# A change to a kernel

A Trainium2 kernel in raw Bass. Each change is traced through the code before it is run; then its result is given, and at the end why.

## The inputs

From the reference program:

~~~python
kernel_name = 'mk_seq_postln_d4_jaxref_r8_9b6edc'
~~~

The reference program's inputs, by name, type and shape:

~~~text
L0_attn_hidden_states: float32 [2, 512, 512]
L0_attn_w_qkv: float32 [768, 512]
L0_attn_b_qkv: float32 [768]
L0_attn_w_dense: float32 [512, 512]
L0_attn_b_dense: float32 [512]
L0_ffn_Wq: float32 [64, 512]
L0_ffn_Wr: float32 [48, 64]
L0_ffn_aux_keys: float32 [128, 64]
L0_ffn_aux_values: float32 [128, 512]
L0_ffn_Wvd: float32 [32, 512]
L0_ffn_Wvu: float32 [512, 32]
L0_ffn_Wu1: float32 [128, 512]
L0_ffn_bu1: float32 [128]
L0_ffn_Wu2: float32 [1, 128]
L0_ffn_bu2: float32 [1]
L0_ffn_gate_w1: float32 []
L0_ffn_gate_bias: float32 []
L0_ffn_log_rel: float32 [128]
L1_attn_Wq: float32 [4096, 512]
L1_attn_Wk: float32 [1024, 512]
L1_attn_Wv: float32 [1024, 512]
L1_attn_Wo: float32 [512, 4096]
L1_ffn_Wg: float32 [1376, 512]
L1_ffn_Wu: float32 [1376, 512]
L1_ffn_Wd: float32 [512, 1376]
L1_ffn_ag: float32 [1376]
L1_ffn_au: float32 [1376]
L1_ffn_ad: float32 [512]
L2_attn_Wq: float32 [512, 512]
L2_attn_bq: float32 [512]
L2_attn_Wk: float32 [512, 512]
L2_attn_bk: float32 [512]
L2_attn_Wv: float32 [512, 512]
L2_attn_bv: float32 [512]
L2_attn_Wo: float32 [512, 512]
L2_attn_bo: float32 [512]
L2_ffn_gate_w: float32 [8, 512]
L2_ffn_base_w: float32 [512, 512]
L2_ffn_base_b: float32 [512]
L2_ffn_lora_A: float32 [8, 16, 512]
L2_ffn_lora_B: float32 [8, 512, 16]
L3_attn_wq: float32 [512, 512]
L3_attn_wk: float32 [512, 128]
L3_attn_wv: float32 [512, 128]
L3_attn_wo: float32 [512, 512]
L3_ffn_w1q: float32 [1376, 128]
L3_ffn_a1: float32 [2, 512]
L3_ffn_b1: float32 [1376, 2]
L3_ffn_w3q: float32 [1376, 128]
L3_ffn_a3: float32 [2, 512]
L3_ffn_b3: float32 [1376, 2]
L3_ffn_w2q: float32 [512, 344]
L3_ffn_a2: float32 [2, 1376]
L3_ffn_b2: float32 [512, 2]
~~~

## The kernel

This version passes the check below. Parts that the changes do not touch are left out, as marked.

~~~python
from contextlib import ExitStack
import numpy as np
import concourse.bass as bass
from concourse import mybir
F32 = mybir.dt.float32
BF16 = mybir.dt.bfloat16
F32R = mybir.dt.float32r
U32 = mybir.dt.uint32
ALU = mybir.AluOpType
ACT = mybir.ActivationFunctionType
AX = mybir.AxisListType
P = 128
NB = 2
T = 512
NT = T // P
D = 512
NC = D // P
# ... lines 18 to 27 left out
L1H, L1KV, L1D, GQ = 32, 8, 128, 4
M1 = 11
# ... lines 30 to 32 left out
    def __init__(self, sem, name, per=0):
        self.sem, self.name, self.per, self.total = sem, name, per, 0
    def at(self, n):
        return Signal.batch * self.per + n
# ... lines 37 to 47 left out
        self.whole, self.sem, self.before = whole, whole.sem, before
    def at(self, n):
        return self.before + n
class Steps:
    def __init__(self, eng, sig):
        self.eng, self.sig, self.n = eng, sig, 0
    def done(self, ins):
        self.n += 1
        ins.then_inc(self.sig.sem, 1)
        return self.n
    def wait(self, n=None):
        self.eng.wait_ge(self.sig.sem, self.n if n is None else n)
# ... lines 60 to 62 left out
def build(nc, d, out):
# ... lines 64 to 68 left out
    def sb(name, shape, dt=F32, where=None):
        return (where or ctx).enter_context(nc.sbuf_tensor(name, shape, dt))
    with ctx:
        PS = ctx.enter_context(nc.psum_tensor("PS", [P, 8, 512], F32))
        XBB = sb("XBB", [P, NB, NT, D])
        XTT = sb("XTT", [P, NB, NC, T])
# ... lines 75 to 83 left out
        S = sb("S", [P, 2, D])
# ... lines 85 to 117 left out
            def tensor(self, pe):
                pass
            def scalar(self, act):
                pass
# ... lines 122 to 127 left out
        class Tail(Stage):
# ... lines 129 to 145 left out
            def turn(self, pe, u, ps):
                pe.wait_ge(self.s_x.sem, self.s_x.at(u + 1))
                for c in range(NC):
                    x = pe.transpose(ps[:, c * P:(c + 1) * P], self.XB[:, u, c * P:(c + 1) * P], ident[:, :])
                x.then_inc(self.s_tp.sem, 1)
            def tensor(self, pe):
                for t in range(NT + 2):
                    if t < NT and self.y:
                        if t >= 2 and not self.banks:
                            pe.wait_ge(self.s_v.sem, self.s_v.at(t - 1))
                        self.y(pe, t, PS[:, self.y_bank(t), :]).then_inc(self.s_y.sem, 1)
                    if t >= 2 and not self.last:
                        if t >= 4:
                            pe.wait_ge(self.s_t.sem, self.s_t.at(t - 3))
                        self.turn(pe, t - 2, PS[:, self.t_bank(t), :])
# ... lines 161 to 187 left out
            def finish(self, dve, u):
                dve.wait_ge(self.s_r.sem, self.s_r.at(u + 1))
                src = S[:, u % 2, :] if self.y or self.y_done else self.XB[:, u, :]
                dve.tensor_scalar(self.XB[:, u, :], src, mv[:, u % 2, 0:1], rstd[:, u % 2, :],
                                  ALU.subtract, ALU.mult).then_inc(self.s_x.sem, 1)
# ... lines 193 to 208 left out
            def take(self, act, t, ps):
                act.wait_ge(self.s_tp.sem, self.s_tp.at(t + 1))
                act.copy(self.XT[:, :, t * P:(t + 1) * P], ps.rearrange("p (c q) -> p c q", c=NC))\
                   .then_inc(self.s_t.sem, 1)
            def scalar(self, act):
                for t in range(0 if self.last else NT):
                    self.take(act, t, PS[:, self.t_bank(t), :])
        L1 = ExitStack()
# ... lines 217 to 225 stand in the diff
        qT = sb("qT", [P, 3, T], F32, L1)
        RA = sb("RA", [P, 2, T], F32, L1)
        RB = sb("RB", [P, 2, T], F32, L1)
        PR = sb("PR", [P, 2, SCOLS], F32, L1)
        PRT = sb("PRT", [P, 2, NT, T], F32, L1)
        OTH = sb("OTH", [P, GQ, T], F32R, L1)
        OTL = sb("OTL", [P, GQ, T], F32R, L1)
        NX = sb("NX", [P, 2, NT], F32, L1)
        SM = sb("SM", [P, 2, NT], F32, L1)
        RCP = sb("RCP", [P, 2, NT], F32, L1)
        Wo1H = sb("Wo1H", [P, GQ, D], F32R, L1)
        Wo1L = sb("Wo1L", [P, GQ, D], F32R, L1)
        L1.close()
# ... lines 239 to 266 left out
        AUX = 6
# ... lines 268 to 272 left out
        class Attention16(Stage):
            def __init__(self, W, Wo, nkv, scale, loaded, cols=None, vbias=None, rope=False, bo=None,
                         bias_loaded=None):
                self.W, self.Wo, self.scale, self.loaded, self.bias_loaded = W, Wo, scale, loaded, bias_loaded
                self.nkv, self.rep, self.wide = nkv, NH // nkv, nkv == NH
                self.cols, self.vbias, self.rope, self.bo = cols, vbias, rope, bo
                self.slots = 24 if self.wide else 32
                self.VA = V_all if self.wide else V_few
                one = [(0, "k", 0), (0, "q", 0), (0, "k", 1), (0, "q", 1), (0, "k", 2), (0, "q", 2), (0, "k", 3),
# ... lines 282 to 288 stand in the diff
                self.out_step = 11 if self.wide else 10
                M, V = len(self.chunks), NB * NT if self.wide else NB
                events = dict(
                    ones_loaded=16, proj_psum=M, v_psum=V, v_ready=V,
                    pads_ready=2, turned=M if rope else 0, rotated=M if rope else 0, hi_ready=M, rest_ready=M,
                    mid_ready=M, lo_ready=M, rows0_loaded=96 * len(range(0, M, 3)),
                    rows1_loaded=96 * len(range(1, M, 3)), rows2_loaded=96 * len(range(2, M, 3)),
# ... lines 296 to 298 left out
                    biased=NB * NT if bo is not None else 0)
                self.on = {k: s16[k].claim(n) for k, n in events.items()}
                self.on["taken"] = self.on["turned" if rope else "rest_ready"]
                self.tails = [Tail(b, self.y_tile, banks=True, biased=self.on["biased"] if bo is not None else None)
# ... lines 303 to 317 left out
            def bias(self, m, p=slice(0, P)):
# ... lines 319 to 321 left out
            def bank(self, m):
                return self.banks[m] if m < self.each else AUX
            def project(self, pe, m, c):
                on = self.on
                b, kind, i = self.chunks[m]
                at = P * i + (D if kind == "k" else 0)
                if c == 0 and m >= 6 and self.bank(m) == AUX:
                    pe.wait_ge(*self.aux)
                if c == 0 and m < 8 and self.wide and m in (4, 5):
# ... lines 331 to 336 stand in the diff
                        pe.wait_ge(S_xT[b].sem, 16)
                x = pe.matmul(PS[:, self.bank(m), :], self.W[:, c, at:at + P], XTT[:, b, c, :],
                              start=(c == 0), stop=(c == NC - 1))
                if c == NC - 1:
                    x.then_inc(s16["proj_psum"].sem, 1)
                    if self.bank(m) == AUX:
                        self.aux = on["taken"].sem, on["taken"].at(m + 1)
            def project_v(self, pe, b, t, c):
                on, n = self.on, self.nkv * HD
                at = D + n
                bank = AUX if b else 4 + t if self.wide else 7
                if b and c == 0 and (self.wide or t == 0):
                    pe.wait_ge(*self.aux)
                ps = PS[:, bank, :] if self.wide else PS[:, bank, t * P:(t + 1) * P]
                x = pe.matmul(ps, XTT[:, b, c, t * P:(t + 1) * P], self.W[:, c, at:at + n],
                              start=(c == 0), stop=(c == NC - 1))
                if c == NC - 1 and (self.wide or t == NT - 1):
                    x.then_inc(s16["v_psum"].sem, 1)
                    if bank == AUX:
                        self.aux = on["v_ready"].sem, on["v_ready"].at(NT * b + t + 1 if self.wide else b + 1)
            def scores(self, pe, G, a):
# ... lines 358 to 361 left out
                elif self.wide:
                    pe.wait_ge(on["taken"].sem, on["taken"].at(2 * u + 2))
                else:
                    pe.wait_ge(on["taken"].sem, on["taken"].at(u + 2))
# ... lines 366 to 389 left out
            def scoresT(self, pe, s, k):
# ... lines 391 to 393 left out
                elif self.wide:
                    pe.wait_ge(on["taken"].sem, on["taken"].at(n + 5))
                elif n == 0:
                    pe.wait_ge(on["taken"].sem, on["taken"].at(4))
# ... lines 398 to 413 left out
            def pv(self, pe, G, part):
                on, b = self.on, G // GROUPS
                if part == 0 and G == 0:
                    pe.wait_ge(on["pads_ready"].sem, on["pads_ready"].at(2))
                    if self.wide:
                        pe.wait_ge(on["taken"].sem, on["taken"].at(8))
# ... lines 420 to 453 left out
            def aside(self, pe, s, k):
                if self.wide and s == 0:
                    if k < 4:
                        self.project(pe, 6, k)
                    elif 5 <= k < 9:
                        self.project(pe, 7, k - 5)
                first = 1 if self.wide else 6
                if s in self.late and first <= k < first + NC:
                    self.project(pe, self.late[s], k - first)
# ... lines 463 to 470 left out
                if 0 <= t < NT and k >= 7:
                    for c in ((0,), (1,), (2, 3))[k - 7]:
                        if c == 0:
                            pe.wait_ge(*self.aux)
                        x = self.out_part(pe, 0, t, c, AUX)
# ... lines 476 to 478 left out
            def turn_first(self, pe, t):
                pe.wait_ge(*self.aux)
                self.tails[0].turn(pe, t, PS[:, AUX, :])
                self.aux = self.tails[0].s_t.sem, self.tails[0].s_t.at(t + 1)
# ... lines 483 to 489 stand in the diff
                    for t in range(NT):
                        for c in range(NC):
                            self.project_v(pe, 0, t, c)
                    for c in range(NC):
                        self.project(pe, 3, c)
                for G in range(2):
                    for a in range(6):
# ... lines 497 to 499 left out
                        if not self.wide:
                            if G == 0 and 1 <= a <= 4:
                                self.project(pe, 4, a - 1)
                        elif G == 0:
                            self.project_v(pe, 0, a // 2, 2 * (a % 2))
                            self.project_v(pe, 0, a // 2, 2 * (a % 2) + 1)
                        elif a < 2:
                            self.project_v(pe, 0, 3, 2 * a)
                            self.project_v(pe, 0, 3, 2 * a + 1)
                        else:
                            self.project(pe, 4 + (a - 2) // 2, 2 * (a % 2))
                            self.project(pe, 4 + (a - 2) // 2, 2 * (a % 2) + 1)
# ... lines 512 to 548 left out
            def take(self, dve, m):
                on, ps = self.on, PS[:, self.bank(m), :]
                if self.rope:
                    dve.wait_ge(on["rotated"].sem, on["rotated"].at(m + 1))
                dve.wait_ge(on["hi_ready"].sem, on["hi_ready"].at(m + 1))
                if m >= 2:
                    dve.wait_ge(on["lo_ready"].sem, on["lo_ready"].at(m - 1))
                if self.rope:
                    x = dve.tensor_tensor(REST[:, m % 2, :], ROT[:, m % 2, :], HI[:, m % 3, :], ALU.subtract)
                elif self.cols is None:
                    x = dve.tensor_tensor(REST[:, m % 2, :], ps, HI[:, m % 3, :], ALU.subtract)
                else:
                    x = dve.scalar_tensor_tensor(REST[:, m % 2, :], ps, self.bias(m), HI[:, m % 3, :],
                                                 ALU.add, ALU.subtract)
                x.then_inc(s16["rest_ready"].sem, 1)
            def turn(self, dve, m):
                on, ps = self.on, PS[:, self.bank(m), :]
                dve.wait_ge(on["proj_psum"].sem, on["proj_psum"].at(m + 1))
                if m >= 2:
                    dve.wait_ge(on["rotated"].sem, on["rotated"].at(m - 1))
                lo, hi = slice(0, 64), slice(64, P)
                dve.scalar_tensor_tensor(ROT_A[:, m % 2, :], ps, self.bias(m), rope_cos, ALU.add, ALU.mult)
                dve.scalar_tensor_tensor(ROT_B[lo, m % 2, :], ps[hi], self.bias(m, hi), rope_sin[hi],
                                         ALU.add, ALU.mult)
                dve.scalar_tensor_tensor(ROT_B[hi, m % 2, :], ps[lo], self.bias(m, lo), rope_sin[lo],
                                         ALU.add, ALU.mult).then_inc(s16["turned"].sem, 1)
            def take_v(self, dve, b, t):
# ... lines 576 to 578 left out
                bank = AUX if b else 4 + t if self.wide else 7
# ... lines 580 to 691 left out
            def low(self, pool, m):
                on = self.on
                pool.wait_ge(on["mid_ready"].sem, on["mid_ready"].at(m + 1))
                pool.tensor_tensor(LOW[:, m % 3, :], REST[:, m % 2, :], MID[:, m % 3, :], ALU.subtract)\
                    .then_inc(s16["lo_ready"].sem, 1)
            def split_max(self, pool, G):
# ... lines 698 to 704 left out
                pool.tensor_tensor(NMR[:, :], nm, n3[:, 0, :], ALU.subtract).then_inc(s16["max_step"].sem, 1)
# ... lines 706 to 769 left out
            def high(self, act, m):
                on = self.on
                if self.rope:
                    act.wait_ge(on["rotated"].sem, on["rotated"].at(m + 1))
                else:
                    act.wait_ge(on["proj_psum"].sem, on["proj_psum"].at(m + 1))
                if m >= 3:
                    act.wait_ge(*self.rows(m - 3))
                if self.rope:
                    x = act.copy(HI[:, m % 3, :], ROT[:, m % 2, :])
                elif self.cols is None:
                    x = act.copy(HI[:, m % 3, :], PS[:, self.bank(m), :])
                else:
                    x = act.activation(HI[:, m % 3, :], PS[:, self.bank(m), :], ACT.Identity, bias=self.bias(m))
                x.then_inc(s16["hi_ready"].sem, 1)
            def middle(self, act, m):
                on = self.on
                act.wait_ge(on["rest_ready"].sem, on["rest_ready"].at(m + 1))
                act.copy(MID[:, m % 3, :], REST[:, m % 2, :]).then_inc(s16["mid_ready"].sem, 1)
# ... lines 789 to 804 left out
            def take_ctx(self, act, C, bank):
# ... lines 806 to 811 left out
                act.copy(XTT[:, b, c, :], PS[:, bank, :]).then_inc(s16["ctxT_ready"].sem, 1)
            def take_out(self, act, G):
                on = self.on
                act.wait_ge(on["pv_ready"].sem, on["pv_ready"].at(3 * G + 3))
                act.copy(OT[:, :], PS[:, 7, :]).then_inc(s16["outT_ready"].sem, 1)
# ... lines 817 to 903 left out
            def sync(self, sp, prefetch):
# ... lines 905 to 916 left out
                for G in range(1, NB * GROUPS):
                    self.load_max(sp, G)
                    if self.wide and G in (2, 3):
                        self.load_rows(sp, 4 + G)
                    if G - self.lag in self.late:
                        self.load_rows(sp, self.late[G - self.lag])
# ... lines 923 to 928 stand in the diff
        G = sb("G", [64, 2 * P], F32, F0)
        AVT = sb("AVT", [32, P], F32, F0)
        PT0 = sb("PT0", [P, D], F32, F0)
        RS = sb("RS", [P, NB, NT, 2 * P], F32, F0)
        MRP = sb("MRP", [P, NB, NT, P], F32, F0)
        M8 = sb("M8", [P, NT, 8], F32, F0)
        EX = sb("EX", [P, NB, NT, P], F32, F0)
        W0T = sb("W0T", [P, NB, T], F32, F0)
        GA = sb("GA", [P, 12, NB * NT], F32, F0)
        F0.close()
# ... lines 939 to 954 left out
        class Ffn0(Stage):
            b = 0
            def __init__(self):
                one = Tail(0, self.y_tile, times=2.0)
# ... lines 959 to 967 left out
            def tensor(self, pe):
# ... lines 969 to 1002 left out
                for n in range(NB * NT + 2):
# ... lines 1004 to 1012 left out
                    if n >= 2:
                        b, t = divmod(n - 2, NT)
                        if t >= 2:
                            pe.wait_ge(self.tails[b].s_t.sem, self.tails[b].s_t.at(t - 1))
# ... lines 1017 to 1026 left out
            def scalar(self, act):
# ... lines 1028 to 1044 left out
                for b in range(NB):
                    act.wait_ge(f0["wT_psum"].sem, b + 1)
                    act.copy(W0T[:, b, :], PS[:, 3, :]).then_inc(f0["wT_ready"].sem, 1)
                for b in range(NB):
                    for t in range(NT):
                        self.tails[b].take(act, t, self.x_bank(b, t))
                    if b == 0:
                        act.wait_ge(self.tails[0].s_t.sem, self.tails[0].s_t.at(NT))
# ... lines 1053 to 1130 left out
        NG, NU = 8, 16
        s1 = {k: sig("l1_" + k) for k in (
            "a_loaded b_loaded wo_loaded a_hi a_lo b_hi b_lo wo_hi wo_lo proj read rope v_psum v_ready scores negmax "
# ... lines 1134 to 1138 left out
        Wo1 = WB[:, 3072:5120].rearrange("p (h n) -> p h n", h=GQ)
        XH = [XHa, XHb]
        XL = [XLa, XLb]
        OFF = [0, 128, 384, 768]
# ... lines 1143 to 1149 stand in the diff
                if b == 0 and j in (0, 2):
                    k = "a" if j == 0 else "b"
                    pe.wait_ge(s1[k + "_hi"].sem, g + 1)
                    pe.wait_ge(s1[k + "_lo"].sem, g + 1)
                if g == 0 and j == 0:
                    pe.wait_ge(s1_xh.sem, NC * (b + 1))
                if p >= 2:
                    pe.wait_ge(s1["read"].sem, p - 1)
                w, n = (A1H, A1L) if j < 2 else (B1H, B1L), (P, 0, 0, P, 2 * P)[j]
                for c in range(NC):
                    if g == 0 and j == 0:
                        pe.wait_ge(s1_xl.sem, NC * b + c + 1)
                    pairs = ((w[0], XH[b]), (w[1], XH[b]), (w[0], XL[b]))
                    for i, (a, x) in enumerate(pairs):
                        x = pe.matmul(PS[:, p % 2, :], a[:, c, n:n + P], x[:, c, :],
                                      start=(c == 0 and i == 0), stop=(c == NC - 1 and i == 2))
                    if c == NC - 1:
                        x.then_inc(s1["proj"].sem, 1)
                    yield
            def project_v(self, pe, u):
                if u >= 2:
                    pe.wait_ge(s1["added"].sem, 4 * (u - 1))
                for t in range(NT):
                    for c in range(NC):
                        x = pe.matmul(PS[:, 7, t * P:(t + 1) * P], XTT[:, u % NB, c, t * P:(t + 1) * P],
# ... lines 1175 to 1179 left out
                    pe.wait_ge(s1["rope"].sem, 5 * u + h + 2)
# ... lines 1181 to 1211 left out
            def output(self, pe, u):
# ... lines 1213 to 1215 left out
                pe.wait_ge(s1["oT"].sem, GQ * (u + 1))
# ... lines 1217 to 1226 left out
            def tensor(self, pe):
# ... lines 1228 to 1233 left out
                for n in range(GQ * NU):
                    u, h = divmod(n, GQ)
                    ahead = 5 * u + (3, 4, 6, 7)[h]
                    q = self.project(pe, ahead) if ahead < 5 * NU else iter(())
# ... lines 1238 to 1248 left out
                    if h == 1 and u + 1 < NU:
                        for _ in self.project(pe, 5 * u + 5):
                            pass
                    if h == 2 and u + 1 < NU:
                        self.project_v(pe, u + 1)
                n = GQ * NU - 1
                for t in range(2):
                    self.tails[0].turn(pe, t, PS[:, t, :])
                for i in range(NT):
                    self.transpose_probs(pe, n, i)
                for t in range(2, NT):
                    pe.wait_ge(self.tails[0].s_t.sem, self.tails[0].s_t.at(t - 1))
# ... lines 1261 to 1266 stand in the diff
                if p >= 2:
                    dve.wait_ge(s1["rope"].sem, p - 1)
                ps, slot, c = PS[:, p % 2, :], p % 2, 2 if p % 5 == 0 else 0
                dve.tensor_tensor(RA[:, slot, :], ps, TAB[:, c, :], ALU.mult)
                dve.tensor_tensor(RB[0:64, slot, :], ps[64:128], TAB[64:128, c + 1, :], ALU.mult)
                dve.tensor_tensor(RB[64:128, slot, :], ps[0:64], TAB[0:64, c + 1, :], ALU.mult)\
                   .then_inc(s1["read"].sem, 1)
            def take_v(self, dve, u):
                dve.wait_ge(s1["v_psum"].sem, u + 1)
                if u:
                    dve.wait_ge(s1["pv"].sem, GQ * u)
                dve.tensor_copy(V1[:, :, :], PS[:, 7, :].rearrange("p (t n) -> p t n", t=NT))\
                   .then_inc(s1["v_ready"].sem, 1)
            def take_o(self, dve, n):
                h = n % GQ
# ... lines 1282 to 1284 left out
                dve.tensor_tensor(OTL[:, h, :], PS[:, 6, :], OTH[:, h, :].bitcast(F32), ALU.subtract)\
# ... lines 1286 to 1294 left out
            def vector(self, dve, st):
# ... lines 1296 to 1327 left out
                dve.wait_ge(s1["added"].sem, NT * NU)
                self.tails[1].vector(dve, st)
            def first_tail(self, dve, st, k):
                if k == 0:
                    dve.wait_ge(s1["added"].sem, NT * (NU - 1))
# ... lines 1333 to 1344 left out
            def high(self, act, g, which):
                if which == "a":
                    act.wait_ge(s1["a_loaded"].sem, 16 * (g + 1))
                    if g:
                        act.wait_ge(s1["proj"].sem, 5 * (NB * g - 1) + 2)
                    act.copy(A1H[:, :, :], A1[:, :, 0:256]).then_inc(s1["a_hi"].sem, 1)
                elif which == "b":
                    act.wait_ge(s1["b_loaded"].sem, 16 * (g + 1))
                    if g:
                        act.wait_ge(s1["proj"].sem, 5 * NB * g)
                    act.copy(B1H[:, :, :], B1).then_inc(s1["b_hi"].sem, 1)
                else:
                    act.wait_ge(s1["wo_loaded"].sem, 16 * (g + 1))
                    if g:
                        act.wait_ge(s1["y"].sem, 4 * NB * g)
                    act.copy(Wo1H[:, :, :], Wo1).then_inc(s1["wo_hi"].sem, 1)
            def x_high(self, act, b):
                for c in range(NC):
                    act.copy(XH[b][:, c, :], XTT[:, b, c, :]).then_inc(s1_xh.sem, 1)
            def x_low(self, pool, b, parts=range(NC)):
                for c in parts:
                    pool.wait_ge(s1_xh.sem, NC * b + c + 1)
                    pool.tensor_tensor(XL[b][:, c, :], XTT[:, b, c, :], XH[b][:, c, :].bitcast(F32), ALU.subtract)\
                        .then_inc(s1_xl.sem, 1)
            def parts(self, n):
                u, h = divmod(n, GQ)
# ... lines 1371 to 1374 left out
                    return g + 1, "a"
                if (b, h) == (1, 2) and g + 1 < NG:
                    return g + 1, "b"
# ... lines 1378 to 1383 stand in the diff
                        if n:
                            self.copy_pT(act, n - 1, i)
                        w, at = (NT - i) * P, OFF[NT - 1 - i]
# ... lines 1387 to 1392 left out
                for t in range(2):
                    self.tails[0].take(act, t, PS[:, t, :])
                for i in range(NT):
# ... lines 1396 to 1401 stand in the diff
                pool.wait_ge(s1["read"].sem, p + 1)
                if j == 0:
                    if u >= 2:
                        pool.wait_ge(s1["scores"].sem, 16 * (u - 1))
                    out = kT[:, u % 2, :]
                else:
                    n = GQ * u + j - 1
# ... lines 1409 to 1411 left out
                pool.tensor_tensor(out, RA[:, p % 2, :], RB[:, p % 2, :], ALU.add).then_inc(s1["rope"].sem, 1)
            def low(self, pool, g, which):
                if which == "a":
                    pool.wait_ge(s1["a_hi"].sem, g + 1)
                    pool.tensor_tensor(A1L[:, :, :], A1[:, :, 0:256], A1H[:, :, :].bitcast(F32), ALU.subtract)\
                        .then_inc(s1["a_lo"].sem, 1)
                elif which == "b":
                    pool.wait_ge(s1["b_hi"].sem, g + 1)
                    pool.tensor_tensor(B1L[:, :, :], B1, B1H[:, :, :].bitcast(F32), ALU.subtract)\
                        .then_inc(s1["b_lo"].sem, 1)
                else:
                    pool.wait_ge(s1["wo_hi"].sem, g + 1)
                    pool.tensor_tensor(Wo1L[:, :, :], Wo1, Wo1H[:, :, :].bitcast(F32), ALU.subtract)\
                        .then_inc(s1["wo_lo"].sem, 1)
            def gpsimd(self, pool):
                self.low(pool, 0, "b")
# ... lines 1428 to 1430 left out
                for n in range(GQ * NU):
                    u, h = divmod(n, GQ)
                    if self.parts(n):
                        self.low(pool, *self.parts(n))
# ... lines 1435 to 1440 left out
                    if ahead < 5 * NU:
                        self.sum(pool, ahead)
                    if h == 1 and u + 1 < NU:
                        self.sum(pool, 5 * u + 5)
# ... lines 1445 to 1450 stand in the diff
                    self.load_a(sp, g)
                    self.load_b(sp, g)
                    self.load_o(sp, g)
# ... lines 1454 to 1470 left out
        F1 = ExitStack()
        RING = 4
        HH = sb("HH", [P, 2, T], F32R, F1)
# ... lines 1474 to 1481 stand in the diff
        H1 = WB[:, 3072:4096].rearrange("p (s n) -> p s n", s=2)
        AD = WB[:, 4096:4608]
# ... lines 1484 to 1489 stand in the diff
                    ins = pe.matmul(PS[:, b, :], w, x, start=(i == 0), stop=(i == len(pairs) - 1))
            return ins
        M = NB * M1
        class Ffn1(Stage):
            b = 0
            def __init__(self):
                one = Tail(0, y_done=(f1["down"], M1), mul=AD)
# ... lines 1497 to 1503 stand in the diff
                for kind, (w, x) in enumerate(((high, XH2), (high, XL2), (low, XH2))):
                    if kind == 2:
                        pe.wait_ge(f1["w_lo"].sem, m + 1)
                    for bank, a in ((m % 2, 0), (2 + m % 2, 512)):
                        for c in range(NC):
                            if m % M1 == 0 and kind == 0 and not a:
# ... lines 1510 to 1520 stand in the diff
                        pe.wait_ge(self.tails[0].s_t.sem, self.tails[0].s_t.at(t + 1))
                    rows = slice(t * P, (t + 1) * P)
                    for i, (h, w) in enumerate(((HH, high), (HL, high), (HH, low))):
                        x = pe.matmul(PS[:, 4 + t, :], h[:, m % 2, rows], w,
# ... lines 1525 to 1531 stand in the diff
                            self.tails[0].turn(pe, t, PS[:, 4 + t, :])
                    elif m == M1 + 2:
                        for t in range(2, NT):
# ... lines 1535 to 1551 stand in the diff
                    act.wait_ge(f1["gu_psum"].sem, m + 1)
                    if m >= 2:
                        act.wait_ge(f1["h"].sem, m - 1)
                    act.activation(SG[:, m % 2, :], PS[:, m % 2, :], ACT.Silu, scale=AGU[:, 0, m % M1:m % M1 + 1])\
                       .then_inc(f1["silu"].sem, 1)
                    if m == M1 + 2:
                        for t in range(2, NT):
                            self.tails[0].take(act, t, PS[:, 4 + t, :])
                    act.wait_ge(f1["h"].sem, m + 1)
                    if m >= 2:
                        act.wait_ge(f1["down"].sem, m - 1)
                    act.copy(HH[:, m % 2, :], H1[:, m % 2, :]).then_inc(f1["h_hi"].sem, 1)
                    if m + 2 < M:
                        self.high(act, m + 2)
# ... lines 1566 to 1576 stand in the diff
                dve.scalar_tensor_tensor(H1[:, m % 2, :], PS[:, 2 + m % 2, :], AGU[:, 1, m % M1:m % M1 + 1],
                                         SG[:, m % 2, :], ALU.mult, ALU.mult).then_inc(f1["h"].sem, 1)
                dve.wait_ge(f1["h_hi"].sem, m + 1)
# ... lines 1580 to 1587 stand in the diff
                    self.hidden(dve, m)
                    if 2 <= m < 2 + NC:
                        self.split_x(dve, 1, m - 2)
                    if m == M1:
                        one.mean(dve, st, 0, PS[:, 4, :])
                        one.mean(dve, st, 1, PS[:, 5, :])
                        one.finish(dve, 0)
                    if m == M1 + 1:
                        one.finish(dve, 1)
                        one.mean(dve, st, 2, PS[:, 6, :])
                        one.mean(dve, st, 3, PS[:, 7, :])
                        one.finish(dve, 2)
# ... lines 1600 to 1614 stand in the diff
                for m in (2, 3):
                    self.load(sp, m)
                sp.dma_start(AGU[:, :, :], d["f1_agu"]).then_inc(f1["scales_loaded"].sem, 16)
                sp.dma_start(AD, d["f1_ad"].partition_broadcast(P)).then_inc(f1["scales_loaded"].sem, 16)
                sp.dma_start(b2v, d["b2v"].partition_broadcast(P)).then_inc(S_b2.sem, 16)
                sp.dma_start(bo2, d["b2o"].partition_broadcast(P)).then_inc(S_b2.sem, 16)
# ... lines 1621 to 1628 stand in the diff
        LG = sb("LG", [P, NB * NT, 8], F32, F2)
        M82 = sb("M82", [P, NB * NT, 8], F32, F2)
        I8 = sb("I8", [P, NB * NT, 8], U32, F2)
# ... lines 1632 to 1642 left out
        class Ffn2(Stage):
            b = 0
            def __init__(self):
                one = Tail(0, self.low_part, add=f2_b)
                self.tails = [one, Tail(1, self.low_part, add=f2_b, after=one)]
            def base_part(self, pe, b, t):
                for c in range(NC):
                    pe.matmul(PS[:, t, :], XTT[:, b, c, t * P:(t + 1) * P], f2_base[:, c, :], start=(c == 0), stop=False)
            def low_part(self, pe, b, t):
                return pe.matmul(PS[:, t, :], LT[:, b, t * P:(t + 1) * P], f2_B, start=False, stop=True)
            def low(self):
                return PS[:, 4:8, :].rearrange("p a (s n) -> p (a s) n", s=2)
            def x_bank(self, t):
                return PS[:, 5 + 2 * (t % 2), :]
            def tensor(self, pe):
                pe.wait_ge(S_f2.sem, 16)
                for b in range(NB):
                    for t in range(NT):
                        for c in range(NC):
                            x = pe.matmul(self.low()[:, NT * b + t, 0:136], XTT[:, b, c, t * P:(t + 1) * P],
# ... lines 1663 to 1671 left out
                one, two = self.tails
                pe.wait_ge(f2["lT_ready"].sem, 1)
                for t in range(NT):
                    self.low_part(pe, 0, t).then_inc(one.s_y.sem, 1)
                pe.wait_ge(f2["lT_ready"].sem, 2)
                for t in range(NT):
                    pe.wait_ge(one.s_v.sem, one.s_v.at(t + 1))
                    self.base_part(pe, 1, t)
                    self.low_part(pe, 1, t).then_inc(two.s_y.sem, 1)
# ... lines 1681 to 1686 stand in the diff
            def scalar(self, act):
                act.wait_ge(f2["diff"].sem, 1)
                act.activation(GW[:, 1, :], GW[:, 0, :], ACT.Exp).then_inc(f2["exp"].sem, 1)
                for b in range(NB):
                    act.wait_ge(f2["lT_psum"].sem, b + 1)
                    act.copy(LT[:, b, :], PS[:, 4 + 2 * b, :]).then_inc(f2["lT_ready"].sem, 1)
                for tail in self.tails:
                    for t in range(NT):
                        tail.take(act, t, self.x_bank(t))
# ... lines 1696 to 1698 left out
            def vector(self, dve, st):
# ... lines 1700 to 1702 left out
                st.link(dve.tensor_copy(LG[:, :, :], self.low()[:, :, P:P + 8]))
# ... lines 1704 to 1706 left out
                dve.tensor_tensor(GW[:, 0, :], M82[:, :, 1], M82[:, :, 0], ALU.subtract)\
# ... lines 1708 to 1757 left out
        class Ffn3(Stage):
            b = 0
            def __init__(self):
                one = Tail(0, self.y_tile, last=True)
# ... lines 1762 to 1773 left out
            def gate_up(self, pe, b, m):
                n = M3 * b + m
                if n >= 2:
                    pe.wait_ge(f3["h"].sem, n - 1)
                cols = slice(m * P, (m + 1) * P)
                gated(pe, m, [(f3_w1[:, cols], XS[:, b, :]), (BP[:, cols], Z[:, b, :])],
                      [(f3_w3[:, cols], XS[:, b, :]),
                       (BP[:, M3 * P + m * P:M3 * P + (m + 1) * P], Z[:, b, :])])\
                    .then_inc(f3["gu_psum"].sem, 1)
# ... lines 1783 to 1793 left out
            def tensor(self, pe):
                pe.wait_ge(S_f3.sem, 80)
                for b in range(NB):
                    for c in range(NC):
                        x = pe.matmul(PS[0:LR, 7 - 2 * b, :], f3_a13[:, c, :], XTT[:, b, c, :],
                                      start=(c == 0), stop=(c == NC - 1))
                    x.then_inc(f3["z_psum"].sem, 1)
                pe.wait_ge(f3_b_lo.sem, 2)
                for b in range(NB):
                    pe.wait_ge(f3["xs"].sem, b + 1)
                    pe.wait_ge(f3["z"].sem, b + 1)
                    for m in range(M3):
                        self.gate_up(pe, b, m)
                        if b and m in (1, 3, 5, 7):
                            self.y_tile(pe, 0, m // 2)
                    self.two_columns(pe, b)
                for t in range(NT):
                    self.y_tile(pe, 1, t)
            def scalar(self, act):
                act.wait_ge(S_f3.sem, 80)
                for k in range(2):
                    act.copy(BP[:, k * M3 * P:(k + 1) * M3 * P], f3_b[:, k * M3 * P:(k + 1) * M3 * P])\
                       .then_inc(f3_b_hi.sem, 1)
                for b in range(NB):
                    for m in range(M3):
                        n = M3 * b + m
                        act.wait_ge(f3["gu_psum"].sem, n + 1)
                        if n >= 2:
                            act.wait_ge(f3["h"].sem, n - 1)
                        act.activation(SG3[:, m % 2, :], PS[:, m % 2, :], ACT.Silu).then_inc(f3["silu"].sem, 1)
                    act.wait_ge(f3["z2_psum"].sem, b + 1)
                    if b:
                        act.wait_ge(self.tails[0].s_y.sem, self.tails[0].s_y.at(NT))
                    act.mul(Z2[:, :], PS[:, 6, :], 0.5).then_inc(f3["z2"].sem, 1)
            def narrow(self, dve, st, b):
# ... lines 1829 to 1834 left out
                low = slice(32, 64)
                dve.scalar_tensor_tensor(Z[low, b, :], PS[low, 7 - 2 * b, :], 0.5, Z[low, b, :].bitcast(F32),
                                         ALU.mult, ALU.subtract).then_inc(f3["z"].sem, 1)
# ... lines 1838 to 1846 left out
            def vector(self, dve, st):
                self.narrow(dve, st, 0)
                low = slice(64, 96)
                dve.wait_ge(f3_b_hi.sem, 1)
                dve.tensor_tensor(BP[low, 0:M3 * P], f3_b[low, 0:M3 * P],
                                  BP[low, 0:M3 * P].bitcast(F32), ALU.subtract).then_inc(f3_b_lo.sem, 1)
                one = self.tails[0]
# ... lines 1854 to 1875 left out
            def gpsimd(self, pool):
                low, up = slice(64, 96), slice(M3 * P, 2 * M3 * P)
# ... lines 1878 to 1914 left out
        def prefetch2(sp, k):
            if k == 0:
                sp.dma_start(WC[:, 0:3616], d["f2_w"]).then_inc(S_f2.sem, 16)
                sp.wait_ge(a2.on["proj_psum"].sem, a2.on["proj_psum"].at(NB * 8))
                sp.wait_ge(a2.on["v_psum"].sem, a2.on["v_psum"].at(NB * NT))
# ... lines 1920 to 1930 left out
        f1s = [Ffn1()]
        a2 = Attention16(W2, Wo2, 32, 0.25, load2, bcols[:, 5:13], b2v, False, bo2, bias_loaded=bias2)
        f2s = [Ffn2()]
        a3 = Attention16(W3, Wo3, 8, 0.25, load3)
# ... lines 1935 to 1976 left out
        def _(sp):
            def until(stage):
                sp.wait_ge(S_bar.sem, 4 * (stages.index(stage) + 1))
            sp.dma_start(XTT[:, 0], d["xT"][0]).then_inc(S_xT[0].sem, 16)
# ... lines 1981 to 1986 left out
            sp.dma_start(XTT[:, 1], d["xT"][1]).then_inc(S_xT[1].sem, 16)
# ... lines 1988 to 1992 left out
            sp.dma_start(TAB[:, :, :], d["c_rope1"]).then_inc(s1_tab.sem, 16)
            a1.sync(sp)
            sp.wait_ge(s1["v_psum"].sem, NU)
# ... lines 1996 to 2044 left out
def layout(i):
# ... lines 2046 to 2123 left out
    a2 = np.zeros((P, 12, 32), f)
# ... lines 2125 to 2142 left out
~~~

## The check

Each version is built for the chip and then run in the instruction-level simulator with its race detector on. The run must end, and the outputs must be finite and agree with the reference within bounds. A version can fail by a data race, a semaphore race, a deadlock, NaN or inf, wrong values, a read of memory that it has not written, or a refusal by the build. The simulator fills memory that was never written with NaN and refuses most reads of bytes that still belong to an earlier tile.

## Change 1, to the kernel above

~~~diff
--- before.py
+++ after.py
@@ -217,9 +217,9 @@
         XHa = sb("XHa", [P, NC, T], F32R, L1)
         A1H = sb("A1H", [P, NC, 256], F32R, L1)
         A1L = sb("A1L", [P, NC, 256], F32R, L1)
-        TAB = sb("TAB", [P, 4, T], F32, L1)
         B1H = sb("B1H", [P, NC, 384], F32R, L1)
         B1L = sb("B1L", [P, NC, 384], F32R, L1)
+        TAB = sb("TAB", [P, 4, T], F32, L1)
         XHb = sb("XHb", [P, NC, T], F32R, L1)
         kT = sb("kT", [P, 2, T], F32, L1)
         V1 = sb("V1", [P, NT, P], F32, L1)
@@ -282,7 +282,8 @@
                        (0, "q", 3)] if self.wide else [(0, "k", 0), (0, "q", 0), (0, "q", 1), (0, "q", 2), (0, "q", 3)]
                 self.chunks = one + [(1, kind, i) for _, kind, i in one]
                 self.each = len(one)
-                self.banks = (0, 1, 2, 3, 4, 5, AUX, 7) if self.wide else (0, 1, 2, 4, AUX)
+                self.banks = (0, 1, 2, 3, 4, 5, AUX, 7) if self.wide else (4, AUX, 2, 5, AUX)
+                self.begun = 0 if rope else 4 if self.wide else 2
                 self.late = {3: 8, 4: 9, 5: 10, 6: 11, 7: 12, 8: 13, 9: 14, 10: 15} if self.wide else \
                     {1: 5, 2: 6, 4: 7, 6: 8, 8: 9}
                 self.lag = 1 if self.wide else 3 if rope else 2
@@ -331,6 +332,8 @@
                     pe.wait_ge(on["v_ready"].sem, on["v_ready"].at(m - 3))
                 if c == 0 and m == 7 and self.wide:
                     pe.wait_ge(on["v_ready"].sem, on["v_ready"].at(4))
+                if c == 0 and m == 4 and not self.wide:
+                    pe.wait_ge(on["taken"].sem, on["taken"].at(2))
                 if c == 0 and m == 5 and not self.wide:
                     pe.wait_ge(*self.aux)
                     if self.rope:
@@ -483,7 +486,7 @@
             def tensor(self, pe):
                 on, last = self.on, NB * GROUPS
                 self.loaded(pe)
-                for m in range(4 if self.wide else 3):
+                for m in range(self.begun, 4 if self.wide else 3):
                     for c in range(NC):
                         self.project(pe, m, c)
                 if not self.wide:
@@ -923,6 +926,7 @@
                     if G >= 12:
                         prefetch(sp, G - 12)
         F0 = ExitStack()
+        sb("F0_gap", [P, 1024], F32, F0)
         QF = sb("QF", [64, NB, T], F32, F0)
         GEL = sb("GEL", [P, NB, T], F32, F0)
         RKT = sb("RKT", [48, P], F32, F0)
@@ -1143,7 +1147,7 @@
         class Attention1(Stage):
             b = 0
             def __init__(self):
-                self.tails = [Tail(b) for b in range(NB)]
+                self.tails = [Tail(b, banks=True) for b in range(NB)]
             def project(self, pe, p):
                 u, j = divmod(p, 5)
                 g, b = divmod(u, NB)
@@ -1261,6 +1265,7 @@
                     self.tails[0].turn(pe, t, PS[:, t % 2, :])
                 self.weighted(pe, n)
                 self.output(pe, NU - 1)
+                f1s[0].gate_up(pe, 0)
                 self.tails[1].tensor(pe)
             def rope(self, dve, p):
                 dve.wait_ge(s1["proj"].sem, p + 1)
@@ -1378,6 +1383,9 @@
             def scalar(self, act):
                 self.x_high(act, 1)
                 for n in range(GQ * NU):
+                    if n == GQ * NU - 2:
+                        act.wait_ge(s1["proj"].sem, 5 * NU)
+                        f1s[0].high(act, 0)
                     if self.parts(n):
                         self.high(act, *self.parts(n))
                     for i in range(NT):
@@ -1396,6 +1404,8 @@
                     self.copy_pT(act, GQ * NU - 1, i)
                 for t in range(2, NT):
                     self.tails[0].take(act, t, PS[:, t % 2, :])
+                act.wait_ge(self.tails[0].s_t.sem, self.tails[0].s_t.at(NT))
+                f1s[0].begin_scalar(act)
                 self.tails[1].scalar(act)
             def sum(self, pool, p):
                 u, j = divmod(p, 5)
@@ -1445,6 +1455,8 @@
                     if n >= GQ * NU - 2:
                         for t in range(2):
                             self.tails[0].root(pool, 2 * (n - (GQ * NU - 2)) + t)
+                f1s[0].low(pool, 0)
+                f1s[0].begin_gpsimd(pool)
                 self.tails[1].gpsimd(pool)
             def sync(self, sp):
                 for g in range(1, NG):
@@ -1474,8 +1486,8 @@
         HL = sb("HL", [P, 2, T], F32R, F1)
         SG = sb("SG", [P, 2, T], F32, F1)
         AGU = sb("AGU", [P, 2, M1], F32, F1)
-        XH2 = sb("XH2", [P, NB, NC, T], F32R, F1)
-        XL2 = sb("XL2", [P, NB, NC, T], F32R, F1)
+        XH2b = sb("XH2b", [P, NC, T], F32R, F1)
+        XL2b = sb("XL2b", [P, NC, T], F32R, F1)
         WH = sb("WH", [P, RING, 1536], F32R, F1)
         WL = sb("WL", [P, RING, 1536], F32R, F1)
         F1.close()
@@ -1484,6 +1496,12 @@
         f1 = {k: sig("f1_" + k) for k in (
             "scales_loaded w0 w1 w2 w3 x_hi x_lo w_hi w_lo gu_psum silu h h_hi h_lo down").split()}
         f1w = [WB[:, 0:1536], WB[:, 1536:3072], WC[:, 0:1536], WC[:, 1536:3072]]
+        flat = lambda x: x[:, :, :].rearrange("p a b -> p (a b)")
+        rows_lo = [flat(A1H)[:, 0:T], flat(A1H)[:, T:2 * T], flat(A1L)[:, 0:T], flat(A1L)[:, T:2 * T]]
+        XH2 = [[XHa[:, c, :] for c in range(NC)], [XH2b[:, c, :] for c in range(NC)]]
+        XL2 = [rows_lo, [XL2b[:, c, :] for c in range(NC)]]
+        WHs = [flat(B1H)] + [WH[:, (m - 1) % RING, :] for m in range(1, NB * M1)]
+        WLs = [flat(B1L)] + [WL[:, (m - 1) % RING, :] for m in range(1, NB * M1)]
         def gated(pe, m, gate, up):
             for b, pairs in ((m % 2, gate), (2 + m % 2, up)):
                 for i, (w, x) in enumerate(pairs):
@@ -1497,7 +1515,7 @@
                 self.tails = [one, Tail(1, y_done=(f1["down"], M), mul=AD, after=one)]
             def gate_up(self, pe, m):
                 b = m // M1
-                high, low = WH[:, m % RING, :], WL[:, m % RING, :]
+                high, low = WHs[m], WLs[m]
                 if m >= 2:
                     pe.wait_ge(f1["h"].sem, m - 1)
                 pe.wait_ge(f1["w_hi"].sem, m + 1)
@@ -1510,11 +1528,11 @@
                                 pe.wait_ge(f1["x_hi"].sem, NC * b + c + 1)
                             if m % M1 == 0 and kind == 1 and not a:
                                 pe.wait_ge(f1["x_lo"].sem, NC * b + c + 1)
-                            ins = pe.matmul(PS[:, bank, :], w[:, a + c * P:a + (c + 1) * P], x[:, b, c, :],
+                            ins = pe.matmul(PS[:, bank, :], w[:, a + c * P:a + (c + 1) * P], x[b][c],
                                             start=(kind == 0 and c == 0), stop=(kind == 2 and c == NC - 1))
                 ins.then_inc(f1["gu_psum"].sem, 1)
             def down(self, pe, m):
-                high, low = WH[:, m % RING, 1024:1536], WL[:, m % RING, 1024:1536]
+                high, low = WHs[m][:, 1024:1536], WLs[m][:, 1024:1536]
                 pe.wait_ge(f1["h_lo"].sem, m + 1)
                 for t in range(NT):
                     if m == M1:
@@ -1525,7 +1543,7 @@
                                       start=(m % M1 == 0 and i == 0), stop=(m % M1 == M1 - 1 and i == 2))
                 x.then_inc(f1["down"].sem, 1)
             def tensor(self, pe):
-                for m in range(M):
+                for m in range(1, M):
                     self.gate_up(pe, m)
                     if m == M1 + 1:
                         for t in range(2):
@@ -1535,17 +1553,23 @@
                             self.tails[0].turn(pe, t, PS[:, 4 + t, :])
                         self.down(pe, M1)
                         self.down(pe, M1 + 1)
-                    elif m:
+                    else:
                         self.down(pe, m - 1)
                 self.down(pe, M - 1)
-                self.tails[1].tensor(pe)
+                pe.wait_ge(f1["h"].sem, M)
+                a2.loaded(pe)
+                for m, t in ((0, None), (1, 0), (2, 1), (3, 2)):
+                    for c in range(NC):
+                        a2.project(pe, m, c)
+                    if t is not None:
+                        self.tails[1].turn(pe, t, PS[:, 4 + t, :])
+                self.tails[1].turn(pe, 3, PS[:, 7, :])
             def high(self, act, m):
                 act.wait_ge(f1["w%d" % (m % RING)].sem, 16 * (m // RING + 1))
-                if m >= RING:
+                if m > RING:
                     act.wait_ge(f1["down"].sem, m - RING + 1)
-                act.copy(WH[:, m % RING, :], f1w[m % RING]).then_inc(f1["w_hi"].sem, 1)
+                act.copy(WHs[m], f1w[m % RING]).then_inc(f1["w_hi"].sem, 1)
             def scalar(self, act):
-                self.high(act, 0)
                 self.high(act, 1)
                 act.wait_ge(f1["scales_loaded"].sem, 32)
                 for m in range(M):
@@ -1566,11 +1590,20 @@
                     if m == M1 + 1:
                         for t in range(2):
                             self.tails[0].take(act, t, PS[:, 4 + t, :])
-                self.tails[1].scalar(act)
+                for t in range(NT):
+                    self.tails[1].take(act, t, PS[:, 4 + t, :])
+            def begin_scalar(self, act):
+                for c in range(NC):
+                    act.copy(XH2[0][c], XTT[:, 0, c, :]).then_inc(f1["x_hi"].sem, 1)
+            def begin_gpsimd(self, pool):
+                for c in range(NC):
+                    pool.wait_ge(f1["x_hi"].sem, c + 1)
+                    pool.tensor_tensor(XL2[0][c], XTT[:, 0, c, :], XH2[0][c].bitcast(F32), ALU.subtract)\
+                        .then_inc(f1["x_lo"].sem, 1)
             def split_x(self, dve, b, c):
-                dve.tensor_copy(XH2[:, b, c, :], XTT[:, b, c, :]).then_inc(f1["x_hi"].sem, 1)
+                dve.tensor_copy(XH2[b][c], XTT[:, b, c, :]).then_inc(f1["x_hi"].sem, 1)
                 dve.wait_ge(f1["x_hi"].sem, NC * b + c + 1)
-                dve.tensor_tensor(XL2[:, b, c, :], XTT[:, b, c, :], XH2[:, b, c, :].bitcast(F32), ALU.subtract)\
+                dve.tensor_tensor(XL2[b][c], XTT[:, b, c, :], XH2[b][c].bitcast(F32), ALU.subtract)\
                    .then_inc(f1["x_lo"].sem, 1)
             def hidden(self, dve, m):
                 dve.wait_ge(f1["silu"].sem, m + 1)
@@ -1580,8 +1613,6 @@
                 dve.tensor_tensor(HL[:, m % 2, :], H1[:, m % 2, :], HH[:, m % 2, :].bitcast(F32),
                                   ALU.subtract).then_inc(f1["h_lo"].sem, 1)
             def vector(self, dve, st):
-                for c in range(NC):
-                    self.split_x(dve, 0, c)
                 dve.wait_ge(f1["scales_loaded"].sem, 32)
                 one = self.tails[0]
                 for m in range(M):
@@ -1600,15 +1631,16 @@
                         one.finish(dve, 3)
                 self.tails[1].vector(dve, st)
             def gpsimd(self, pool):
-                for m in range(M):
-                    pool.wait_ge(f1["w_hi"].sem, m + 1)
-                    w = f1w[m % RING]
-                    pool.tensor_tensor(WL[:, m % RING, :], w, WH[:, m % RING, :].bitcast(F32), ALU.subtract)\
-                        .then_inc(f1["w_lo"].sem, 1)
+                for m in range(1, M):
+                    self.low(pool, m)
                     if m in (M1 + 2, M1 + 3):
                         for t in range(2):
                             self.tails[0].root(pool, 2 * (m - M1 - 2) + t)
                 self.tails[1].gpsimd(pool)
+            def low(self, pool, m):
+                pool.wait_ge(f1["w_hi"].sem, m + 1)
+                pool.tensor_tensor(WLs[m], f1w[m % RING], WHs[m].bitcast(F32), ALU.subtract)\
+                    .then_inc(f1["w_lo"].sem, 1)
             def load(self, sp, m):
                 sp.dma_start(f1w[m % RING], d["f1_w"][m % M1]).then_inc(f1["w%d" % (m % RING)].sem, 16)
             def sync(self, sp):
@@ -1621,8 +1653,9 @@
                 for m in range(RING, M):
                     sp.wait_ge(f1["w_lo"].sem, m - RING + 1)
                     self.load(sp, m)
-                    if m in (4, 5, 6, 7):
-                        at = slice((m - 4) * 2048, (m - 3) * 2048)
+                    if m in (15, 16, 17, 18):
+                        at = slice((m - 15) * 2048, (m - 14) * 2048)
+                        sp.wait_ge(f1["gu_psum"].sem, M1)
                         sp.dma_start(WA[:, at], d["w2"][:, at]).then_inc(S_w2.sem, 16)
         F2 = ExitStack()
         LO = sb("LO", [P, NB, NT, P], F32, F2)
@@ -1681,6 +1714,11 @@
                     if t >= 2:
                         pe.wait_ge(one.s_t.sem, one.s_t.at(t - 1))
                     one.turn(pe, t, self.x_bank(t))
+                a3.loaded(pe)
+                pe.wait_ge(one.s_t.sem, one.s_t.at(NT))
+                for m in range(2):
+                    for c in range(NC):
+                        a3.project(pe, m, c)
                 for t in range(NT):
                     pe.wait_ge(*((two.s_t.sem, two.s_t.at(t - 1)) if t >= 2 else (one.s_t.sem, one.s_t.at(t + 3))))
                     two.turn(pe, t, self.x_bank(t))
~~~

### Trace

1. Hunks in order.
- L1: TAB moves behind B1H/B1L; addresses shift.
- Attention16: narrow banks (4, AUX, 2, 5, AUX); `begun` is 0 with rope, 4 wide, 2 narrow; new wait on taken.at(2) at m == 4; tensor starts at `begun`.
- F0_gap: 4 KiB ahead of the F0 tiles.
- Attention1: tails with banks=True; f1 gate_up(0) on PE, high(0) and begin_scalar on ACT, low(0) and begin_gpsimd on POOL.
- F1: XH2b/XL2b only; batch 0 uses XHa, A1H, A1L; WHs[0]/WLs[0] are B1H/B1L; WHs[m] is slot (m-1)%4.
- Ffn1: loops start at 1; a2.project 0..3 interleaved with turns into banks 4..7; high waits only if m > RING; WA loads move to m = 15..18 behind gu_psum ≥ 11.
- Ffn2: a3.loaded, wait on one.s_t.at(4), a3.project 0, 1.

2. Shapes. B1H is 4×384 = 1536 per partition, as f1w. A1H and A1L are 4×256 = 1024, two rows of 512 each. XHa is [P,4,512]. All are F32R, as WH, XH2 and XL2 were. Writers are ACT copy and POOL tensor_tensor on SBUF, both legal.

3. high(0) into B1H. The last readers are the projections; total proj is 5·16 = 80, and ACT waits `proj ≥ 5 * NU`. Can 80 arrive before ACT passes n = 62? ahead < 80 last holds at n = 61 (u = 15, h = 1): ahead = 79. n = 60 gives 78, n = 59 gives 77, n = 58 gives 76, n = 57 gives 75. PE finishes p = 79 in trip 61, which needs ACT work only up to trip 61. No cycle. POOL low "b" of g = 7 read B1H and preceded projections through b_lo. The source f1w[0] = WB[0:1536] waits on w0 ≥ 16; the line issuing that load is left out. It must come before Ffn1.sync, whose printed loop starts at m = 2.

4. low(0) writes B1L after w_hi ≥ 1, which carries proj ≥ 80. begin_scalar writes XHa after that same ACT wait, and reads XTT[:,0] after `s_t.at(NT)`, a same-engine completion wait. begin_gpsimd writes A1H/A1L after x_hi, which comes after proj ≥ 80. These writes are closed against PE. Earlier POOL reads of XHa (x_low) came before projections through s1_xl.

5. gate_up(0) on PE writes banks 0 and 2 in a1. Bank 0 last held the turn of t = 2, read by ACT take; the wait x_hi ≥ 1 follows begin_scalar, which follows s_t.at(4). That closes bank 0. Bank 2 is a scores or transpose bank of a1 (lines left out). ACT's exps and copy_pT of n = 63 precede begin_scalar in ACT's queue; PE's own chain (transpose_probs, weighted, output) lies ahead of gate_up and needs scores → negmax → exp → pT. The reads look chained. tails[1] then turns into `t_bank(t)`; banks=True changes that choice, whose definition is left out. In Tail.tensor, turn of u = t-2 uses t_bank(t) while take uses t_bank(u), so the period is 2. If t_bank returned 0 or 2, the gate result would be overwritten, and the printed lines do not settle the mapping. No deadlock: gate_up needs w_lo ≥ 1, x_lo, from POOL ahead of tails[1].gpsimd, and those need only tail 0.

6. Weight ring. WHs[1..4] are slots 0..3, WHs[5] is slot 0 again. high(5) waits down ≥ 5-4+1 = 2, that is down(0) and down(1); down(1) is the last reader of WHs[1]. m = 4 takes slot 3 first and needs no wait. m = 21: slot 0, down ≥ 18 covers down(17). The source ring f1w[m%4] keeps its w_lo wait. The down order on PE is unchanged: m = 1 runs down(0), and `else` equals `elif m` for m ≥ 1. Counts w_hi, w_lo, x_hi (4 from ACT, then DVE) keep their values. x_hi is now incremented by ACT in a1 and by DVE in Ffn1, with a stage barrier between, so no ambiguity.

7. Aliasing of F1 tiles over L1 tiles. XHa, A1H, A1L, B1H, B1L (8+4+4+6+6 = 28 KiB from the start of L1) stay live in Ffn1. F1 allocates HH 4, HL 4, SG 4 KiB, AGU, XH2b 8, XL2b 8, WH 24, WL 24 KiB. If F1 begins at the same address as L1, HH would cover XHa. The first L1 line printed is XHa, and allocations between lines 239 and 266 are left out. The moved WA loads point elsewhere: they wait for gu_psum ≥ 11, the last read of XH2[0]/XL2[0], and begin at m = 15 behind w_lo ≥ 12. So WA (8192 fp32, 32 KiB) overlaps the L1 start, and F1 tiles sit beyond it. B1H/B1L are last read by down(0); w_lo ≥ 12 follows high(11), which waited down ≥ 8. That write is ordered. The 32 KiB of WA also covers part of TAB, dead by then. F0_gap moves the F0 tiles up by 4 KiB; the sum cannot be formed, and F1 shrinks by 16 KiB.

8. a2.project 0..3 in Ffn1, banks 0..3. PE waits h ≥ 22; hidden(21) follows silu(21), so banks 0–3 are read out (silu(20) completed before h(20)). It reads XTT[:,0], written by takes in ACT trips 12 and 13. Is the take of t = 2, 3 ordered? down(11) waits `tails[0].s_t.at(t + 1)` for all t. Closed. Turns into banks 4+t wait s_x.at(t+1), which follows mean reading bank 4+t. finish(u) waits the root after mean(u). Closed. ACT takes read banks 4..7 while projects write 0..3. a2.project at m < 6 reads no self.aux. a2.loaded needs S_w2, issued at m ≤ 18 in sync; a2.tensor repeats the wait harmlessly.

9. a3.project 0, 1 in Ffn2, banks 4 and 6. Their readers: LT copies (bank 4, 6), behind lT_ready ≥ 2 already waited on PE; DVE reads of low() precede the lT matmuls into those banks. Turns use banks 5 and 7. XTT[:,0] is waited by one.s_t.at(4). W3's load is in left-out lines; prefetch2 shows waits in a2's sync, so it is issued earlier. m = 1 sets self.aux = taken.at(2); Ffn2.tensor is traced before a3.tensor, and m = 4 overwrites it.

10. Narrow banks in a3 and in the first stage (rope, nkv 8). m = 3 writes bank 5, V bank 7, m = 2 bank 2. m = 4 reuses AUX after taken.at(2), the last read of chunk 1. m = 4 < 6, so the self.aux wait does not apply; this new wait guards it and is present. Chunk 0 in bank 4 is reused by scores; `taken.at(u + 2)` and `taken.at(4)` cover chunks 0–3 as they covered bank 4 for chunk 3 before. Bank 5 now holds chunk 3 until taken.at(4); which scores matmul first writes bank 5 is left out. Formerly the same question applied to bank 4.

11. Weighing. No printed line shows a fault. Open points are t_bank under banks=True, bank 5 in narrow scores, and the address overlap of step 7. The riskiest new access is the WA DMA over XHa/A1/B1, closed by `sp.wait_ge(f1["gu_psum"].sem, M1)` with the w_lo wait. The forecast is a pass, with a data race the likeliest alternative.

Verdict before the run: it passes the check (chance of passing: 62 in 100).

### Result

The version passed the check. It also gave the right result on a Trainium2 chip.

## Why change 1 passed

A near version failed with a data race:

~~~text
RaceCondition: Single-core race (core 0)
WRITE(XTT) without proper synchronization with prior op READ(XTT) which is PE instruction #7001, but this WRITE is only synchronized with PE instructions through #6991.
Prior Instruction I-9394 :  PE Matmult wait:S[w3_loaded]>=48 out=[dt.float32@PS_set+2048:[[4096, 128], [1, 512]]] in=[dt.float32@XTT_set:[[4096, 128], [1, 512]], dt.float32@WA_set+512:[[8192, 128], [1, 128]]] start_tensor_calc=True stop_tensor_calc=False tile_size=(128, 128) tile_position=(0, 0) 
[cut]
~~~

From that version to this one:

~~~diff
--- before.py
+++ after.py
@@ -1716,4 +1716,5 @@
                     one.turn(pe, t, self.x_bank(t))
                 a3.loaded(pe)
+                pe.wait_ge(one.s_t.sem, one.s_t.at(NT))
                 for m in range(2):
                     for c in range(NC):
~~~

The weakest place is the early `a3.project(pe, m, c)` in Ffn2.tensor. It reads `XTT[:, b, c, :]` for batch 0, all 512 columns, which ACT fills in four `tail.take` copies. The turn loop above it waits `one.s_t.at(t - 1)` only for t = 2, 3, so takes 0 and 1. The line `pe.wait_ge(one.s_t.sem, one.s_t.at(NT))` covers takes 2 and 3.

The near version lacks that line. Its message shows a PE matmul that waits on `w3_loaded`, starts a group, reads XTT and WA+512, and writes PS+2048. That fits `a3.project(pe, 0, 0)`: a "k" chunk starts at `D` = 512, and bank 4 is 4 × 512 = 2048. The writer is cut from the message. The one added wait counts only the takes of batch 0, and takes 0 and 1 were already waited for, so the writer is take 2 or 3, which waits only on `s_tp` and is therefore tied to a turn (#6991) ahead of the matmul (#7001).

The rule comes from the message and from the Trainium skill, "Trainium Architecture — The Big Picture": engines run in parallel and synchronize only through semaphores. On a chip the matmul could read stale columns (not run). Before the change, this projection ran in the next stage, after the `S_bar` barrier.

The trace in hindsight. Step 9 decided it: "XTT[:,0] is waited by one.s_t.at(4)". Step 8 did the matching check for `a2.project`.

Step 3 is false in "n = 57 gives 75". With u = 14, h = 1, ahead = 5·14 + 4 = 74; p = 75 comes from the extra `self.project(pe, 5 * u + 5)` in that trip. The conclusion stands. Step 1 is too wide in "loops start at 1": only the PE and POOL loops of Ffn1 do; the ACT and DVE loops keep `for m in range(M)`.

Steps 3 (w0 load), 5 (`t_bank`, bank 2), 7 (addresses of WA and F1), 9 (W3's load) and 10 (the reuse of banks 4 and 5 by scores) rested on left-out lines or inference. The pass settles them for this run. The message shows the projection reading W3 from WA.

To carry over. When a matmul is pulled forward across a stage barrier, list every writer of its operands and count whether the waits already on PE reach the last of them; waits placed for bank reuse, such as `at(t - 1)`, can stop short of the final copies.
